# A change to a kernel

A Trainium2 kernel in Tile for eight cores. Each change is traced through the code before it is run; then its result is given, and at the end why.

## The inputs

From the reference program:

~~~python
kernel_name = 'mk_early_fusion_d1_tok_img1024_r4_6f1664'
~~~

The reference program's inputs, by name, type and shape, before any split over the cores:

~~~text
x: bfloat16 [16, 512, 256, 4]
txt: bfloat16 [16, 128, 256]
L0_tok_weight: bfloat16 [256, 4]
L0_tok_weighted_sum: bfloat16 [256, 256]
L0_attn_Wq: bfloat16 [256, 256]
L0_attn_bq: bfloat16 [256]
L0_attn_Wk: bfloat16 [256, 256]
L0_attn_bk: bfloat16 [256]
L0_attn_Wv: bfloat16 [256, 256]
L0_attn_bv: bfloat16 [256]
L0_attn_Wo: bfloat16 [256, 256]
L0_attn_bo: bfloat16 [256]
L0_ffn_sim_matrix: bfloat16 [256, 16]
L0_ffn_gates: bfloat16 [16]
L0_ffn_q_proj: bfloat16 [16, 256, 128]
L0_ffn_k_proj: bfloat16 [16, 256, 128]
L0_ffn_v_proj: bfloat16 [16, 256, 128]
L0_ffn_o_proj: bfloat16 [16, 128, 256]
~~~

## The kernel

This version passes the check below.

~~~python
import numpy as np
from concourse import bass, mybir
from concourse.libnrt import PhysicalAddress, get_dma_mask_from_physical, logical_to_physical_core_id
from concourse.masks import make_identity
ACT = mybir.ActivationFunctionType
OP = mybir.AluOpType
AX = mybir.AxisListType
F32 = mybir.dt.float32
BF = mybir.dt.bfloat16
CORES = ("core_a", "core_b", "hbm")
NB = 2
NT = 5
P = 128
def input_shard_spec():
    return {"x": (CORES, None, None, None), "txt": (CORES, None, None)}
def kernel(tc, ins, outs):
    nc = tc.nc
    out = outs[0]
    x, txt = ins["x"], ins["txt"]
    recv = nc.dram_tensor("recv", [8 * NB, NT * P, 256], BF)
    wdr = nc.dram_tensor("wdr", [NB * NT, 16 * P], BF)
    with tc.sbuf_pool(name="const", bufs=1) as cp, tc.sbuf_pool(name="work", bufs=2) as wp, \
            tc.psum_pool(name="ps", bufs=2) as pp:
        def two_k(name):
            return wp.tile([P, 1024], BF, name=name, tag="pT", bufs=13)
        def four_k(name):
            return wp.tile([P, 2048], BF, name=name, tag="wb", bufs=7)
        def bank2():
            return pp.tile([P, 2, 512], F32, tag="s", name="s")
        def acc():
            return pp.tile([P, 512], F32, tag="acc", name="acc", bufs=1)
        def mbank():
            return pp.tile([P, 512], F32, tag="m", name="m", bufs=2)
        def tbank(shape, dt=BF):
            return pp.tile(shape, dt, tag="t", name="t", bufs=1)
        xs = {(b, t): two_k(f"x{b}{t}") for b in range(NB) for t in range(4)}
        txts = cp.tile([P, NB, 256], BF, name="txts")
        stage = four_k("stage")
        ws_n = stage[:, 0:512].rearrange("p (h i) -> p h i", h=2)
        wbc = stage[:, 512:1536]
        wnat = four_k("wnat")
        wn = {n: wnat[:, 512 * i:512 * i + 512].rearrange("p (h i) -> p h i", h=2) for i, n in enumerate("qkvo")}
        def load_x(b, t):
            nc.sync.dma_start(out=xs[b, t][:], in_=x[b, t * P:(t + 1) * P, :, :].rearrange("p i d -> p (i d)"))
        def load_w(n):
            nc.scalar.dma_start(out=wn[n], in_=ins[f"L0_attn_W{n}"][:, :].rearrange("(h p) i -> p h i", p=P))
        ident = cp.tile([P, P], BF, name="ident")
        make_identity(nc, ident[:])
        nc.sync.dma_start(out=ws_n, in_=ins["L0_tok_weighted_sum"][:, :].rearrange("(h p) i -> p h i", p=P))
        nc.scalar.dma_start(out=wbc, in_=ins["L0_tok_weight"][:, :].rearrange("o d -> (o d)").partition_broadcast(P))
        load_x(0, 0)
        load_w("o")
        load_x(0, 1)
        bv = cp.tile([P, 2], BF, name="bv")
        nc.scalar.dma_start(out=bv[:], in_=ins["L0_attn_bv"][:].rearrange("(h p) -> p h", p=P))
        bo = cp.tile([P, 256], BF, name="bo")
        nc.scalar.dma_start(out=bo[:], in_=ins["L0_attn_bo"][:].partition_broadcast(P))
        load_x(0, 2)
        nc.scalar.dma_start(out=txts[:], in_=txt[:, :, :].rearrange("b p c -> p b c"))
        load_x(0, 3)
        for n in "qkv":
            load_w(n)
        brow = wp.tile([P, 8, P], BF, name="brow", tag="xw", bufs=5)[0:1, :, :].rearrange("p a c -> p (a c)").rearrange("p (n h d) -> p n h d", n=2, d=32)
        nc.vector.memset(brow[:, 0, :, :], 0.0)
        nc.vector.memset(brow[:, 1, :, :], 1.0)
        for n in range(2):
            nc.sync.dma_start(out=brow[:, n, :, 0:16], in_=ins["L0_attn_b" + "qk"[n]][:].rearrange("(o h d) -> o h d", o=1, d=16))
        for t in range(4):
            load_x(1, t)
        sim = cp.tile([P, 2, 16], BF, name="sim")
        nc.sync.dma_start(out=sim[:], in_=ins["L0_ffn_sim_matrix"][:, :].rearrange("(p h) e -> p h e", p=P))
        gt = cp.tile([P, 16], BF, name="gt")
        nc.sync.dma_start(out=gt[:], in_=ins["L0_ffn_gates"][:].partition_broadcast(P))
        wq, wk, wv = (cp.tile([P, 16, 2, 128], BF, name=f"moe_{n}") for n in "qkv")
        wo = cp.tile([P, 16, 256], BF, name="moe_o")
        for n, w in (("q", wq), ("k", wk), ("v", wv)):
            nc.sync.dma_start(out=w[:], in_=ins[f"L0_ffn_{n}_proj"][:, :, :].rearrange("e (p h) c -> p e h c", p=P))
        nc.sync.dma_start(out=wo[:], in_=ins["L0_ffn_o_proj"][:, :, :].rearrange("e h c -> h e c"))
        onesf = cp.tile([P, P], F32, name="onesf")
        nc.vector.memset(onesf[:], 1.0)
        mj = cp.tile([P, 4], F32, name="mj")
        nc.vector.memset(mj[:], 0.0)
        for j in range(4):
            nc.vector.memset(mj[32 * j:32 * j + 32, j:j + 1], 1.0)
        mhalf = cp.tile([P, 16], F32, name="mhalf")
        nc.gpsimd.memset(mhalf[:], -0.5)
        io16 = cp.tile([P, 16], F32, name="io16")
        nc.gpsimd.iota(io16[:], pattern=[[1, 16]], base=0, channel_multiplier=0, allow_small_or_imprecise_dtypes=True)
        warm = pp.tile([P, 512], F32, tag="acc", name="warm", bufs=1)
        wsrc = two_k("wsrc")
        nc.vector.memset(wsrc[:, 0:512], 0.0)
        for _ in range(16):
            nc.tensor.matmul(warm[:], lhsT=wsrc[:, 0:P], rhs=wsrc[:, 0:512], start=True, stop=True)
        def transposed(src, dst_view, eng):
            ps = tbank([P, 2, 2, P])
            for ch in range(2):
                for oh in range(2):
                    nc.tensor.transpose(ps[:, ch, oh, :], src[:, oh, ch * P:(ch + 1) * P], ident[:])
            eng(dst_view, ps)
        wc = four_k("wc")[:].rearrange("p (a d o) -> p a d o", a=2, d=4)
        wsT = cp.tile([P, 2, 256], BF, name="wsT")
        transposed(ws_n, wsT, lambda d, ps: nc.vector.tensor_copy(d[:], ps[:].rearrange("p a b c -> p a (b c)")))
        wbv = wbc.rearrange("p (o d) -> p d o", d=4)
        for ih in range(2):
            for d in range(4):
                nc.vector.tensor_mul(wc[:, ih, d, :], wsT[:, ih, :], wbv[:, d, :])
        wqkT = [cp.tile([P, 2, 16, 32], BF, name=f"w{n}T") for n in "qk"]
        for w in wqkT:
            nc.vector.memset(w[:, :, :, 16:32], 0.0)
        wvT = cp.tile([P, 2, 256], BF, name="wvT")
        woT = cp.tile([P, 2, 256], BF, name="woT")
        bqkf = cp.tile([P, 2, 4], F32, name="bqkf")
        b2 = cp.tile([P, 256], F32, name="b2")
        simf = cp.tile([P, 2, 16], F32, name="simf")
        sn = cp.tile([P, 2, 16], BF, name="sn")
        snn = cp.tile([P, 16], F32, name="snn")
        sig = cp.tile([P, 16], F32, name="sig")
        hb = cp.tile([P, NB, NT, 256], F32, name="hb")
        xn1T = cp.tile([P, NB, 2, NT * P], BF, name="xn1T")
        qkT = cp.tile([P, NB, 2, 4, NT * P], BF, name="qkT")
        qT, kT = (qkT[:, :, n, :, :] for n in range(2))
        v = cp.tile([P, NB, NT, 16, 17], BF, name="v")
        nc.gpsimd.memset(v[:, :, :, :, 16:17], 1.0)
        neg = cp.tile([P, P], F32, name="neg")
        nc.gpsimd.memset(neg[:], 0.0)
        nc.gpsimd.affine_select(out=neg[:], in_=neg[:], compare_op=OP.is_ge, fill=-1e30, base=0, pattern=[[-1, P]], channel_multiplier=1)
        h2 = cp.tile([P, NB, NT, 256], F32, name="h2")
        sums = cp.tile([P, NB, NT, 16], F32, name="sums")
        fq = cp.tile([P, NB, NT * P], BF, name="fq")
        fk = cp.tile([P, NB, NT * P], BF, name="fk")
        fv = cp.tile([P, NB, NT, P], BF, name="fv")
        outs_sb = cp.tile([P, NB, NT, 256], BF, name="outs_sb")
        redoing = [False]
        def wt_(shape, dt, name, bufs=2):
            if redoing[0]:
                return wp.tile(shape, dt, name=name + "_r", bufs=1)
            return wp.tile(shape, dt, name=name, bufs=bufs)
        def norm_tile(src, dst, norm=False):
            st = wt_([P, 6], F32, name="st", bufs=4)
            mv = wt_([P, 2], F32, name="mv", bufs=4)
            va = wt_([P, 2], F32, name="va", bufs=4)
            rs = wt_([P, 2], F32, name="rs", bufs=4)
            nc.vector.bn_stats(st[:], src)
            nc.vector.bn_aggr(mv[:], st[:])
            n = 1 + norm
            nc.vector.tensor_scalar(va[:, 0:1], mv[:, 1:2], 1e-5, None, op0=OP.add)
            if norm:
                nc.vector.tensor_scalar(va[:, 1:2], mv[:, 1:2], 256.0, 1e-36, op0=OP.mult, op1=OP.max)
            nc.gpsimd.tensor_tensor(rs[:, 0:n], va[:, 0:n], mhalf[:, 0:n], op=OP.pow)
            nc.vector.tensor_scalar(dst, src, mv[:, 0:1], rs[:, 0:1], op0=OP.subtract, op1=OP.mult)
            if norm:
                rn = wt_([P, 1], F32, name="rn", bufs=4)
                nc.vector.tensor_scalar(rn[:], rs[:, 1:2], va[:, 0:1], rs[:, 0:1], op0=OP.mult, op1=OP.mult)
                nc.vector.tensor_scalar(rn[:], rn[:], 1e12, None, op0=OP.min)
                return rn
        now = [0.0]
        done = {}
        free = {"s": [0.0, 0.0], "acc": [0.0], "t": [0.0], "m": [0.0, 0.0], "pT": [0.0] * 5, "wb": [0.0] * 4}
        act = [0.0]
        dve = [0.0]
        def mm(out_, lhsT, rhs, start, stop):
            n = 1
            for d in rhs.shape[1:]:
                n *= d
            nc.tensor.matmul(out_, lhsT=lhsT, rhs=rhs, start=start, stop=stop)
            now[0] += max(n, 64) / 1950.0 + 0.003
        def tp(out_, in_):
            nc.tensor.transpose(out_, in_, ident[:])
            now[0] += P / 1950.0 + 0.003
        def take(tag):
            free[tag].sort()
            return free[tag].pop(0)
        def give(tag, after=0.0, n=1):
            free[tag] += [now[0] + after] * n
        def on_act(cost):
            act[0] = max(act[0], now[0] + 0.25) + cost
            return act[0] - now[0]
        def on_dve(cost, start=0.2):
            dve[0] = max(dve[0], now[0] + start) + cost
            return dve[0] - now[0] + 0.1
        def ready_at(w):
            t = 0.0
            for item in w:
                if isinstance(item, float):
                    t = max(t, item)
                elif isinstance(item, tuple) or item == "prep":
                    if item not in done:
                        return None
                    t = max(t, done[item])
                else:
                    if not free[item]:
                        return None
                    t = max(t, min(free[item]))
            return t
        def run(procs):
            procs = [[g, ()] for g in procs]
            while procs:
                best, first = None, None
                for p in procs:
                    t = ready_at(p[1])
                    if t is None:
                        continue
                    if t <= now[0]:
                        best = p
                        break
                    if first is None or t < first:
                        first = t
                if best is None:
                    assert first is not None, [p[1] for p in procs]
                    now[0] = first
                    continue
                try:
                    best[1] = tuple(next(best[0]))
                except StopIteration:
                    procs.remove(best)
        def after(us):
            return now[0] + us
        def prep():
            for n, dst in (("o", woT), ("q", wqkT[0]), ("k", wqkT[1]), ("v", wvT)):
                yield ["m"]
                take("m")
                ps = mbank()[:].bitcast(BF)[:, 0:512].rearrange("p (a b c) -> p a b c", a=2, b=2)
                for ch in range(2):
                    for oh in range(2):
                        tp(ps[:, ch, oh, :], wn[n][:, oh, ch * P:(ch + 1) * P])
                for ch in range(2):
                    if n in "qk":
                        nc.scalar.copy(dst[:, ch, :, 0:16], ps[:, ch, :, :].rearrange("p a (h d) -> p (a h) d", d=16))
                    else:
                        nc.scalar.copy(dst[:, ch, :], ps[:, ch, :, :].rearrange("p a c -> p (a c)"))
                give("m", on_act(0.5))
                if n == "o":
                    yield ["acc", act[0] + 0.1]
                    take("acc")
                    ps = acc()
                    for ch in range(2):
                        mm(ps[:, 0:256], bv[:, ch:ch + 1].to_broadcast([P, P]), woT[:, ch, :], ch == 0, ch == 1)
                    nc.vector.tensor_add(b2[:], ps[:, 0:256], bo[:])
                    done[("b2",)] = now[0]
                    give("acc", on_dve(0.35))
                    yield ["acc"]
                    take("acc")
                    ps = acc()
                    for n in range(2):
                        for g in range(4):
                            mm(ps[:, 4 * n + g:4 * n + g + 1], brow[0:1, n, 4 * g:4 * g + 4, :].rearrange("p a c -> p (a c)"),
                               brow[0:1, 1, 0, 31:32], True, True)
                    nc.vector.tensor_copy(bqkf[:].rearrange("p a b -> p (a b)"), ps[:, 0:8])
                    give("acc", on_dve(0.1))
            done["prep"] = after(on_act(0.0))
        def prep_router():
            nc.vector.tensor_mul(simf[:], sim[:], sim[:])
            yield ["acc"]
            take("acc")
            ps = acc()
            for ch in range(2):
                mm(ps[:, 0:16], onesf[:], simf[:, ch, :], ch == 0, ch == 1)
            nc.vector.tensor_scalar(snn[:], ps[:, 0:16], 1e-24, None, op0=OP.max)
            give("acc", on_dve(0.1))
            nc.gpsimd.tensor_tensor(snn[:], snn[:], mhalf[:], op=OP.pow)
            nc.vector.tensor_mul(sn[:], sim[:], snn[:].unsqueeze(1).to_broadcast([P, 2, 16]))
            nc.scalar.activation(sig[:], gt[:], ACT.Tanh, scale=0.5)
            nc.vector.tensor_scalar(sig[:], sig[:], 0.5, 0.5, op0=OP.mult, op1=OP.add)
            done[("router",)] = after(4.0)
        def tok(b, t):
            if t < 4:
                tag = "t" if b else "s"
                yield [tag]
                take(tag)
                pt = tbank([P, 8, P])[:] if b else pp.tile([P, 2048], BF, tag="s", name="sx")[:, 0:1024].rearrange("p (a c) -> p a c", a=8)
                xv = xs[b, t][:].rearrange("p (h i d) -> p h d i", h=2, d=4)
                for ih in range(2):
                    for d in range(4):
                        tp(pt[:, ih * 4 + d, :], xv[:, ih, d, :])
                xT = wp.tile([P, 8, P], BF, name="xT", tag="xw", bufs=5)
                nc.scalar.copy(xT[:, 0:4, :], pt[:, 0:4, :])
                nc.vector.tensor_copy(xT[:, 4:8, :], pt[:, 4:8, :])
                lat = max(on_act(0.5), on_dve(0.35))
                give(tag, lat)
                give("pT")
                yield ["m", after(lat), ("b2",)]
                take("m")
                ph = mbank()
                for k in range(8):
                    mm(ph[:, 0:256], xT[:, k, :], wc[:, k // 4, k % 4, :], k == 0, k == 7)
                h = ph[:, 0:256]
            else:
                yield [("b2",)]
                h = txts[:, b, :]
            xn = wp.tile([P, 256], BF, name="xn1", bufs=4)
            norm_tile(h, xn[:])
            on_dve(0.5)
            dve[0] += 0.5
            lat = on_dve(0.5) + 0.4
            nc.vector.tensor_add(hb[:, b, t, :], h, b2[:])
            if t < 4:
                give("m", on_dve(0.35))
            yield ["t", after(lat)]
            take("t")
            pt = tbank([P, 2, P])
            for ch in range(2):
                tp(pt[:, ch, :], xn[:, ch * P:(ch + 1) * P])
            nc.scalar.copy(xn1T[:, b, :, t * P:(t + 1) * P], pt[:])
            lat = on_act(0.3)
            give("t", lat)
            done["tok", b, t] = after(lat)
            if b == 1 and all(("tok", b, i) in done for i in range(NT)):
                give("wb")
        def qkv(b):
            yield ["prep"] + [("tok", b, t) for t in range(NT)]
            for n in range(2):
                for g in range(4):
                    yield ["s"]
                    take("s")
                    ps = bank2()
                    pf = ps[:].rearrange("p a c -> p (a c)")
                    for lo, hi in ((0, 512), (512, 640)):
                        for ch in range(2):
                            mm(pf[:, lo:hi], wqkT[n][:, ch, 4 * g:4 * g + 4, :].rearrange("p a c -> p (a c)"), xn1T[:, b, ch, lo:hi], ch == 0, ch == 1)
                    dst = (qT, kT)[n][:, b, g, :]
                    nc.scalar.activation(dst, pf[:, 0:640], ACT.Identity, bias=bqkf[:, n, g:g + 1])
                    lat = on_act(0.7)
                    give("s", lat)
            for t in range(NT):
                yield ["m"]
                take("m")
                ps = mbank()
                for ch in range(2):
                    mm(ps[:, 0:256], xn1T[:, b, ch, t * P:(t + 1) * P], wvT[:, ch, :], ch == 0, ch == 1)
                nc.vector.tensor_copy(v[:, b, t, :, 0:16], ps[:, 0:256].rearrange("p (h d) -> p h d", d=16))
                give("m", on_dve(0.35))
            done["q", b] = after(0.8)
        def true_max(b):
            for qt in range(NT):
                nk = (qt + 1) * P
                mx = wp.tile([P, 4, 4, 32], BF, name="mx", bufs=1)
                nc.vector.memset(mx[:], 0.0)
                for h in range(16):
                    g, j = h // 4, h % 4
                    qh = wp.tile([P, P], BF, name="qh")
                    nc.vector.tensor_scalar(qh[:], qT[:, b, g, qt * P:nk], mj[:, j:j + 1], None, op0=OP.mult)
                    ps = bank2()
                    pf = ps[:].rearrange("p a c -> p (a c)")
                    for lo, hi in ((0, min(nk, 512)), (512, nk)):
                        if lo < hi:
                            nc.tensor.matmul(pf[:, lo:hi], lhsT=qh[:], rhs=kT[:, b, g, lo:hi], start=True, stop=True)
                    nc.vector.tensor_add(pf[:, nk - P:nk], pf[:, nk - P:nk], neg[:])
                    nc.vector.tensor_reduce(mx[:, g, j, 16:17], pf[:, 0:nk], axis=AX.X, op=OP.max, negate=True)
                pt = tbank([P, 4, P])
                for g in range(4):
                    nc.tensor.transpose(pt[:, g, :], mx[:, g, :, :].rearrange("p a c -> p (a c)"), ident[:])
                nc.vector.tensor_add(qT[:, b, :, qt * P:nk], qT[:, b, :, qt * P:nk], pt[:])
        def checked(b):
            yield [("sum", b, t) for t in range(NT)] + ["acc"]
            take("acc")
            ps = acc()
            mn = wp.tile([P, 2], F32, name="mn")
            ok = wp.tile([P, 1], F32, name="ok")
            sm = sums[:, b, :, :].rearrange("p t h -> p (t h)")
            nc.vector.tensor_reduce(mn[:, 0:1], sm, axis=AX.X, op=OP.max)
            nc.vector.tensor_reduce(mn[:, 1:2], sm, axis=AX.X, op=OP.min)
            nc.vector.tensor_scalar(ok[:], mn[:, 0:1], 1e30, None, op0=OP.is_lt)
            nc.vector.scalar_tensor_tensor(ok[:], in0=mn[:, 1:2], scalar=1e-30, in1=ok[:], op0=OP.is_gt, op1=OP.mult)
            mm(ps[:, 0:1], onesf[:], ok[:], True, True)
            fl = wp.tile([P, 1], mybir.dt.int32, name="fl")
            nc.vector.tensor_scalar(fl[:], ps[:, 0:1], P - 0.5, None, op0=OP.is_gt)
            give("acc", 2.0)
            yield [after(2.0), ("proj", b), "acc"]
            safe = nc.values_load(fl[0:1, 0:1], min_val=0, max_val=1)
            with tc.If(safe < 1):
                keep = now[0], act[0], dve[0], dict(free), dict(done)
                now[0] = act[0] = dve[0] = 0.0
                free.update({"s": [0.0, 0.0], "acc": [0.0], "t": [0.0], "m": [0.0, 0.0], "pT": [0.0] * 5, "wb": [0.0] * NT})
                for k in [k for k in done if len(k) > 2 and k[1] == b and k[0] in ("exp", "w", "sum")]:
                    del done[k]
                redoing[0] = True
                true_max(b)
                run([scores(b)] + [chain(b, t) for t in range(NT)])
                run([moe(b)])
                redoing[0] = False
                now[0], act[0], dve[0], old, olddone = keep
                free.update(old)
                done.clear()
                done.update(olddone)
            done["moe", b] = after(0.3)
        pT = {}
        def scores(b):
            yield [("q", b)]
            for qt in range(NT):
                qz = wp.tile([P, 4, 4, P], BF, name="qz", bufs=2)
                for j in range(4):
                    nc.vector.tensor_scalar(qz[:, :, j, :], qT[:, b, :, qt * P:(qt + 1) * P], mj[:, j:j + 1], None, op0=OP.mult)
                lat = on_dve(1.1)
                if qt == 0:
                    yield [after(lat)]
                units = [(kt, gp) for kt in reversed(range(qt + 1)) for gp in range(2)]
                if redoing[0]:
                    units.sort(key=lambda u: u[1])
                for kt, gp in units:
                    yield ["s", "pT"]
                    take("s")
                    take("pT")
                    ps = bank2()
                    for gg in range(2):
                        g = 2 * gp + gg
                        mm(ps[:, gg, :], kT[:, b, g, kt * P:(kt + 1) * P], qz[:, g, :, :].rearrange("p j q -> p (j q)"), True, True)
                    dst = (wp.tile([P, 1024], BF, name="pTr", tag="xw", bufs=5) if redoing[0] else two_k("pT"))[:]
                    pT[b, qt, gp, kt] = dst.rearrange("p (g j q) -> p g j q", g=2, j=4)
                    nc.scalar.activation(dst, ps[:].rearrange("p a c -> p (a c)"), ACT.Exp, scale=0.25)
                    if kt == qt:
                        nc.gpsimd.affine_select(out=dst, in_=dst, compare_op=OP.is_ge, fill=0.0, base=0,
                                                pattern=[[0, 8], [1, P]], channel_multiplier=-1)
                    give("s", on_act(0.91) + 0.1)
                    if kt == (qt if redoing[0] and qt == 0 else 0):
                        done["exp", b, qt, gp] = act[0] + (1.3 if qt == 0 else 0.2)
        wb = {}
        xT2 = {}
        def chain(b, t):
            yield [("exp", b, t, 0), "acc"]
            take("acc")
            po = acc()
            pv = po[:, 0:272].rearrange("p (h d) -> p h d", d=17)
            for h in range(16):
                for kt in range(t + 1):
                    mm(pv[:, h, :], pT[b, t, h // 8, kt][:, h // 4 % 2, h % 4, :], v[:, b, kt, h, :], kt == 0, kt == t)
                if h % 8 == 7:
                    give("pT", 0.1, t + 1)
                if h % 4 == 3 and h < 15:
                    yield [("exp", b, t, 1)] if h == 7 else []
            rc = wt_([P, 16, 1], F32, name="rc")
            nc.vector.reciprocal(rc[:], pv[:, :, 16:17])
            nc.vector.tensor_copy(sums[:, b, t, :].unsqueeze(2), pv[:, :, 16:17])
            done["sum", b, t] = after(0.8)
            at = wt_([P, 256], BF, name="at")
            nc.vector.tensor_mul(at[:].rearrange("p (h d) -> p h d", d=16), pv[:, :, 0:16], rc[:].to_broadcast([P, 16, 16]))
            lat = on_dve(0.5)
            give("acc", lat)
            yield [after(lat), "t"]
            take("t")
            pt = tbank([P, 2, P])
            for ch in range(2):
                tp(pt[:, ch, :], at[:, ch * P:(ch + 1) * P])
            aT = wt_([P, 2, P], BF, name="aT")
            nc.vector.tensor_copy(aT[:], pt[:])
            lat = on_dve(0.2)
            give("t", lat)
            yield [after(lat), "acc"]
            take("acc")
            ph = acc()
            for ch in range(2):
                mm(ph[:, 0:256], aT[:, ch, :], woT[:, ch, :], ch == 0, ch == 1)
            nc.vector.tensor_add(h2[:, b, t, :], ph[:, 0:256], hb[:, b, t, :])
            give("acc", on_dve(0.35))
            xn = wt_([P, 256], BF, name="xn2")
            n2 = norm_tile(h2[:, b, t, :], xn[:], norm=True)
            on_dve(0.6)
            yield [after(on_dve(0.6, 2.0)), "t"]
            take("t")
            pt = tbank([P, 2, P])
            xv = xn[:].rearrange("p (c h) -> p h c", h=2)
            for ch in range(2):
                tp(pt[:, ch, :], xv[:, ch, :])
            xT = xT2[b, t] = xT2[b, t] if redoing[0] else wp.tile([P, 2, P], BF, name="xn2T", bufs=10)
            nc.vector.tensor_copy(xT[:], pt[:])
            lat = on_dve(0.2)
            give("t", lat)
            yield [after(lat), "acc", ("router",)]
            take("acc")
            pl = acc()
            for ch in range(2):
                mm(pl[:, 0:16], xT[:, ch, :], sn[:, ch, :], ch == 0, ch == 1)
            lg = wt_([P, 16], F32, name="lg")
            nc.vector.scalar_tensor_tensor(lg[:], in0=pl[:, 0:16], scalar=n2[:], in1=sig[:], op0=OP.mult, op1=OP.subtract)
            give("acc", on_dve(0.15))
            m8 = wt_([P, 8], F32, name="m8")
            i8 = wt_([P, 8], mybir.dt.uint32, name="i8")
            nc.vector.max_with_indices(m8[:], i8[:], lg[:])
            ie = wt_([P, 2], F32, name="ie")
            nc.vector.tensor_copy(ie[:], i8[:, 0:2])
            fb = wt_([P, 16], F32, name="fb")
            f2 = wt_([P, 16], F32, name="f2")
            nc.vector.tensor_scalar(f2[:], io16[:], ie[:, 1:2], None, op0=OP.is_equal)
            nc.vector.scalar_tensor_tensor(fb[:], in0=io16[:], scalar=ie[:, 0:1], in1=f2[:], op0=OP.is_equal, op1=OP.add)
            ia = wt_([P, 1], F32, name="ia")
            nc.vector.tensor_scalar(ia[:], m8[:, 0:1], 0.0, None, op0=OP.is_le)
            mk = wt_([P, 16], F32, name="mk")
            nc.vector.tensor_scalar(mk[:], lg[:], 0.0, None, op0=OP.is_gt)
            nc.vector.scalar_tensor_tensor(mk[:], in0=fb[:], scalar=ia[:], in1=mk[:], op0=OP.mult, op1=OP.add)
            gm = wt_([P, 1], F32, name="gm")
            nc.vector.tensor_scalar(gm[:], m8[:, 0:1], 0.0, -1.0, op0=OP.max, op1=OP.mult)
            nc.vector.tensor_scalar(lg[:], lg[:], 0.0, None, op0=OP.max)
            nc.scalar.activation(lg[:], lg[:], ACT.Exp, bias=gm[:])
            ws = wt_([P, 1], F32, name="ws")
            we = wt_([P, 16], F32, name="we")
            nc.vector.scalar_tensor_tensor(we[:], in0=lg[:], scalar=1.0, in1=mk[:], op0=OP.mult, op1=OP.mult, accum_out=ws[:])
            nc.vector.reciprocal(ws[:], ws[:])
            wbf = wt_([P, 16], BF, name="wbf", bufs=10)
            nc.vector.tensor_scalar(wbf[:], we[:], ws[:], None, op0=OP.mult)
            on_dve(1.0)
            yield [after(on_dve(0.3, 2.8) + 0.3), "t", "wb"]
            take("t")
            take("wb")
            pw = tbank([16, P])
            tp(pw[:], wbf[:])
            wt = wt_([16, P], BF, name="wt")
            nc.vector.tensor_copy(wt[:], pw[:])
            give("t", on_dve(0.15))
            i = b * NT + t
            nc.sync.dma_start(out=wdr[i, :].rearrange("(e t) -> e t", e=16), in_=wt[:])
            w = wb[b, t] = wb[b, t] if redoing[0] else four_k("wb")[:].rearrange("p (e t) -> p e t", e=16)
            nc.sync.dma_start(out=w.rearrange("p e t -> p (e t)"), in_=wdr[i, :].partition_broadcast(P))
            done["w", b, t] = after(8.5)
        def moe(b):
            if b and not redoing[0]:
                yield [("moe", 0)]
            for t in range(NT):
                yield [("w", b, t)]
                w = wb[b, t]
                xT = xT2[b, t]
                xw = []
                for i in range(4):
                    xw.append(wp.tile([P, 4, 2, P], BF, name="xw", bufs=5))
                    (nc.gpsimd if i == 3 else nc.vector).tensor_mul(xw[i][:], xT[:].unsqueeze(1).to_broadcast([P, 4, 2, P]), w[:, 4 * i:4 * i + 4, :].unsqueeze(2).to_broadcast([P, 4, 2, P]))
                yield [after(on_dve(1.8))]
                for n, wt in enumerate((wq, wk, wv)):
                    yield ["m"]
                    take("m")
                    ps = mbank()
                    for i in range(32):
                        if i % 8 == 0 and i:
                            yield []
                        a, m = wt[:, i // 2, i % 2, :], xw[i // 8][:, i // 2 % 4, i % 2, :]
                        if n == 2:
                            a, m = m, a
                        mm(ps[:, 0:P], a, m, i == 0, i == 31)
                    dst = fv[:, b, t, :] if n == 2 else (fq, fk)[n][:, b, t * P:(t + 1) * P]
                    nc.scalar.copy(dst, ps[:, 0:P])
                    give("m", 0.6)
            done["proj", b] = after(0.6)
        sc = float(1.0 / np.sqrt(128.0))
        def ffn(b, t):
            yield [("moe", b), "s"]
            take("s")
            ps = bank2()
            pf = ps[:].rearrange("p a c -> p (a c)")
            for lo, hi in ((0, 512), (512, 640)):
                mm(pf[:, lo:hi], fq[:, b, t * P:(t + 1) * P], fk[:, b, lo:hi], True, True)
            m = wp.tile([P, 1], F32, name="fm")
            nc.vector.tensor_reduce(m[:], pf[:, 0:640], axis=AX.X, op=OP.max)
            nc.vector.tensor_scalar(m[:], m[:], -sc, None, op0=OP.mult)
            pr = wp.tile([P, 640], BF, name="pr")
            rsum = wp.tile([P, 1], F32, name="rsum", bufs=4)
            nc.scalar.activation(pr[:], pf[:, 0:640], ACT.Exp, scale=sc, bias=m[:], accum_out=rsum[:])
            nc.vector.reciprocal(rsum[:], rsum[:])
            lat = on_dve(0.8) + 0.9
            give("s", lat)
            yield [after(lat + 0.1), "t"]
            take("t")
            pt = tbank([P, NT, P])
            for kt in range(NT):
                tp(pt[:, kt, :], pr[:, kt * P:(kt + 1) * P])
            fpT = wp.tile([P, NT, P], BF, name="fpT")
            nc.scalar.copy(fpT[:], pt[:])
            give("t", 1.1)
            yield [after(1.2), "acc"]
            take("acc")
            po = acc()
            for kt in range(NT):
                mm(po[:, 0:P], fv[:, b, kt, :], fpT[:, kt, :], kt == 0, kt == NT - 1)
            oT = wp.tile([P, P], BF, name="oT")
            nc.scalar.copy(oT[:], po[:, 0:P])
            give("acc", 0.6)
            ow = []
            for i in range(2):
                ow.append(wp.tile([P, 8, P], BF, name="ow", bufs=3))
                (nc.gpsimd if i else nc.vector).tensor_mul(ow[i][:], oT[:].unsqueeze(1).to_broadcast([P, 8, P]), wb[b, t][:, 8 * i:8 * i + 8, :])
            give("wb", 2.0)
            on_dve(0.6, 0.6)
            yield [after(2.0), "m"]
            take("m")
            pe = mbank()
            for e in range(16):
                mm(pe[:, 0:256], ow[e // 8][:, e % 8, :], wo[:, e, :], e == 0, e == 15)
                if e % 4 == 3 and e < 15:
                    yield []
            nc.vector.scalar_tensor_tensor(outs_sb[:, b, t, :], in0=pe[:, 0:256], scalar=rsum[:], in1=h2[:, b, t, :], op0=OP.mult, op1=OP.add)
            give("m", 0.8)
            nc.sync.dma_start(out=out[b, t * P:(t + 1) * P, :], in_=outs_sb[:, b, t, :])
            done["out", b, t] = now[0]
        def routes(arm, r):
            base = arm.logical - arm.logical % 8
            dst = logical_to_physical_core_id(base, arm.node_id_4)
            mask = get_dma_mask_from_physical(logical_to_physical_core_id(base + r, arm.node_id_4), dst)
            return [i for i in range(16) if mask >> i & 1][:4], PhysicalAddress.from_phys(dst, node_id=arm.node_id_4)
        def send(c, s, b, t0, t1):
            for arm in tc.SwitchCoreId([mybir.EngineType.Pool], n=128):
                r = arm.logical % 8
                if r:
                    eng, pa = routes(arm, r)
                    c.remote_dma(recv[r * NB + b, t0 * P:t1 * P, :].rearrange("(t p) c -> p t c", p=P),
                                 outs_sb[:, b, t0:t1, :], remote_sem=c.sems[s], pid=pa.pnc, routing_id=pa.rid,
                                 dma_engine_mask=sum(1 << i for i in eng))
                elif s == 0:
                    c.wait_entry_barrier(synchronizes=[recv[:, :, :]])
        def collect(c, pieces):
            for arm in tc.SwitchCoreId([mybir.EngineType.Pool, mybir.EngineType.SP], n=128):
                for s, b, t0, t1 in pieces if arm.logical % 8 == 0 else ():
                    c.wait_inc(c.sems[s], sum(len(routes(arm, r)[0]) for r in range(1, 8)), acquire=[recv[:, :, :]])
                    tok = slice(t0 * P, t1 * P)
                    nc.sync.dma_start(out=out[:, :, :].rearrange("(r b) t c -> r b t c", b=NB)[1:8, b, tok, :],
                                      in_=recv[:, :, :].rearrange("(r b) t c -> r b t c", b=NB)[1:8, b, tok, :])
        def sends(c, s_, b, t0, t1):
            yield [("out", b, t) for t in range(t0, t1)]
            send(c, s_, b, t0, t1)
            done["sent", s_] = after(6.0)
        def collects(c, pieces):
            yield [("sent", p[0]) for p in pieces]
            collect(c, pieces)
        with tc.collective(replica_groups=[list(range(8))], sems=5, shared_outs=[recv[:, :, :]]) as c:
            with tc.manual_schedule(engines={mybir.EngineType.PE}):
                procs = [tok(0, t) for t in (0, 1, 2, 3, 4)] + [prep(), qkv(0), scores(0)]
                procs += [tok(1, t) for t in range(NT)] + [qkv(1), prep_router(), scores(1)]
                procs += [chain(b, t) for b in range(NB) for t in range(NT)]
                procs += [checked(0), moe(0)] + [ffn(0, t) for t in range(NT)] + [sends(c, 0, 0, 0, NT), checked(1), moe(1), collects(c, [(0, 0, 0, NT)])]
                procs += [ffn(1, t) for t in range(NT)]
                procs += [sends(c, t, 1, 0 if t == 1 else t, t + 1) for t in range(1, NT)]
                run(procs)
            collect(c, [(t, 1, 0 if t == 1 else t, t + 1) for t in range(1, NT)])
~~~

## The check

Each version is built for the chip and then run in the instruction-level simulator with its race detector on. The run must end, and the outputs must be finite and agree with the reference within bounds. A version can fail by a data race, a semaphore race, a deadlock, NaN or inf, wrong values, a read of memory that it has not written, or a refusal by the build. The simulator fills memory that was never written with NaN and refuses most reads of bytes that still belong to an earlier tile. Tile gives a tile its slot at its first write; tiles of one tag take their slots in the order in which the code first writes them, while other ready work may be reordered; a deadlock over slots is found when the kernel is built.

## Change 1, to the kernel above

~~~diff
--- before.py
+++ after.py
@@ -135,18 +135,21 @@
             if redoing[0]:
                 return wp.tile(shape, dt, name=name + "_r", bufs=1)
             return wp.tile(shape, dt, name=name, bufs=bufs)
-        def norm_tile(src, dst, norm=False):
+        def norm_stats(src, norm=False):
             st = wt_([P, 6], F32, name="st", bufs=4)
             mv = wt_([P, 2], F32, name="mv", bufs=4)
             va = wt_([P, 2], F32, name="va", bufs=4)
             rs = wt_([P, 2], F32, name="rs", bufs=4)
             nc.vector.bn_stats(st[:], src)
             nc.vector.bn_aggr(mv[:], st[:])
-            n = 1 + norm
             nc.vector.tensor_scalar(va[:, 0:1], mv[:, 1:2], 1e-5, None, op0=OP.add)
             if norm:
                 nc.vector.tensor_scalar(va[:, 1:2], mv[:, 1:2], 256.0, 1e-36, op0=OP.mult, op1=OP.max)
+            n = 1 + norm
             nc.gpsimd.tensor_tensor(rs[:, 0:n], va[:, 0:n], mhalf[:, 0:n], op=OP.pow)
+            return mv, va, rs
+        def norm_apply(src, dst, stats, norm=False):
+            mv, va, rs = stats
             nc.vector.tensor_scalar(dst, src, mv[:, 0:1], rs[:, 0:1], op0=OP.subtract, op1=OP.mult)
             if norm:
                 rn = wt_([P, 1], F32, name="rn", bufs=4)
@@ -288,10 +291,10 @@
                 yield [("b2",)]
                 h = txts[:, b, :]
             xn = wp.tile([P, 256], BF, name="xn1", bufs=4)
-            norm_tile(h, xn[:])
-            on_dve(0.5)
-            dve[0] += 0.5
-            lat = on_dve(0.5) + 0.4
+            stats = norm_stats(h)
+            yield [after(on_dve(0.55) + 0.8)]
+            norm_apply(h, xn[:], stats)
+            lat = on_dve(0.5, 0.0) + 0.1
             nc.vector.tensor_add(hb[:, b, t, :], h, b2[:])
             if t < 4:
                 give("m", on_dve(0.35))
@@ -452,9 +455,10 @@
             nc.vector.tensor_add(h2[:, b, t, :], ph[:, 0:256], hb[:, b, t, :])
             give("acc", on_dve(0.35))
             xn = wt_([P, 256], BF, name="xn2")
-            n2 = norm_tile(h2[:, b, t, :], xn[:], norm=True)
-            on_dve(0.6)
-            yield [after(on_dve(0.6, 2.0)), "t"]
+            stats = norm_stats(h2[:, b, t, :], norm=True)
+            yield [after(on_dve(0.65) + 0.9)]
+            n2 = norm_apply(h2[:, b, t, :], xn[:], stats, norm=True)
+            yield [after(on_dve(0.6, 0.0) + 0.1), "t"]
             take("t")
             pt = tbank([P, 2, P])
             xv = xn[:].rearrange("p (c h) -> p h c", h=2)
@@ -489,15 +493,16 @@
             gm = wt_([P, 1], F32, name="gm")
             nc.vector.tensor_scalar(gm[:], m8[:, 0:1], 0.0, -1.0, op0=OP.max, op1=OP.mult)
             nc.vector.tensor_scalar(lg[:], lg[:], 0.0, None, op0=OP.max)
+            yield [after(on_dve(1.1) + 0.1)]
             nc.scalar.activation(lg[:], lg[:], ACT.Exp, bias=gm[:])
+            yield [after(on_act(0.2) + 0.15)]
             ws = wt_([P, 1], F32, name="ws")
             we = wt_([P, 16], F32, name="we")
             nc.vector.scalar_tensor_tensor(we[:], in0=lg[:], scalar=1.0, in1=mk[:], op0=OP.mult, op1=OP.mult, accum_out=ws[:])
             nc.vector.reciprocal(ws[:], ws[:])
             wbf = wt_([P, 16], BF, name="wbf", bufs=10)
             nc.vector.tensor_scalar(wbf[:], we[:], ws[:], None, op0=OP.mult)
-            on_dve(1.0)
-            yield [after(on_dve(0.3, 2.8) + 0.3), "t", "wb"]
+            yield [after(on_dve(0.5, 0.0) + 0.1), "t", "wb"]
             take("t")
             take("wb")
             pw = tbank([16, P])
@@ -510,6 +515,7 @@
             w = wb[b, t] = wb[b, t] if redoing[0] else four_k("wb")[:].rearrange("p (e t) -> p e t", e=16)
             nc.sync.dma_start(out=w.rearrange("p e t -> p (e t)"), in_=wdr[i, :].partition_broadcast(P))
             done["w", b, t] = after(8.5)
+        sc = float(1.0 / np.sqrt(128.0))
         def moe(b):
             if b and not redoing[0]:
                 yield [("moe", 0)]
@@ -534,10 +540,12 @@
                             a, m = m, a
                         mm(ps[:, 0:P], a, m, i == 0, i == 31)
                     dst = fv[:, b, t, :] if n == 2 else (fq, fk)[n][:, b, t * P:(t + 1) * P]
-                    nc.scalar.copy(dst, ps[:, 0:P])
-                    give("m", 0.6)
+                    if n == 0:
+                        nc.scalar.activation(dst, ps[:, 0:P], ACT.Copy, scale=sc)
+                    else:
+                        nc.scalar.copy(dst, ps[:, 0:P])
+                    give("m", on_act(0.2))
             done["proj", b] = after(0.6)
-        sc = float(1.0 / np.sqrt(128.0))
         def ffn(b, t):
             yield [("moe", b), "s"]
             take("s")
@@ -545,14 +553,13 @@
             pf = ps[:].rearrange("p a c -> p (a c)")
             for lo, hi in ((0, 512), (512, 640)):
                 mm(pf[:, lo:hi], fq[:, b, t * P:(t + 1) * P], fk[:, b, lo:hi], True, True)
-            m = wp.tile([P, 1], F32, name="fm")
-            nc.vector.tensor_reduce(m[:], pf[:, 0:640], axis=AX.X, op=OP.max)
-            nc.vector.tensor_scalar(m[:], m[:], -sc, None, op0=OP.mult)
+            m = wp.tile([P, 1], F32, name="fm", bufs=4)
+            nc.vector.tensor_reduce(m[:], pf[:, 0:640], axis=AX.X, op=OP.max, negate=True)
             pr = wp.tile([P, 640], BF, name="pr")
             rsum = wp.tile([P, 1], F32, name="rsum", bufs=4)
-            nc.scalar.activation(pr[:], pf[:, 0:640], ACT.Exp, scale=sc, bias=m[:], accum_out=rsum[:])
-            nc.vector.reciprocal(rsum[:], rsum[:])
-            lat = on_dve(0.8) + 0.9
+            yield [after(on_dve(0.75) + 0.1)]
+            nc.scalar.activation(pr[:], pf[:, 0:640], ACT.Exp, bias=m[:], accum_out=rsum[:])
+            lat = on_act(0.75)
             give("s", lat)
             yield [after(lat + 0.1), "t"]
             take("t")
@@ -561,30 +568,34 @@
                 tp(pt[:, kt, :], pr[:, kt * P:(kt + 1) * P])
             fpT = wp.tile([P, NT, P], BF, name="fpT")
             nc.scalar.copy(fpT[:], pt[:])
-            give("t", 1.1)
-            yield [after(1.2), "acc"]
+            lat = on_act(0.65)
+            give("t", lat)
+            yield [after(lat + 0.1), "acc"]
             take("acc")
             po = acc()
             for kt in range(NT):
                 mm(po[:, 0:P], fv[:, b, kt, :], fpT[:, kt, :], kt == 0, kt == NT - 1)
             oT = wp.tile([P, P], BF, name="oT")
             nc.scalar.copy(oT[:], po[:, 0:P])
-            give("acc", 0.6)
+            lat = on_act(0.2)
+            give("acc", lat)
+            yield [after(lat + 0.05)]
             ow = []
             for i in range(2):
                 ow.append(wp.tile([P, 8, P], BF, name="ow", bufs=3))
                 (nc.gpsimd if i else nc.vector).tensor_mul(ow[i][:], oT[:].unsqueeze(1).to_broadcast([P, 8, P]), wb[b, t][:, 8 * i:8 * i + 8, :])
             give("wb", 2.0)
-            on_dve(0.6, 0.6)
-            yield [after(2.0), "m"]
+            on_dve(0.6)
+            yield [after(0.9), "m"]
             take("m")
             pe = mbank()
             for e in range(16):
                 mm(pe[:, 0:256], ow[e // 8][:, e % 8, :], wo[:, e, :], e == 0, e == 15)
                 if e % 4 == 3 and e < 15:
                     yield []
+            nc.vector.reciprocal(rsum[:], rsum[:])
             nc.vector.scalar_tensor_tensor(outs_sb[:, b, t, :], in0=pe[:, 0:256], scalar=rsum[:], in1=h2[:, b, t, :], op0=OP.mult, op1=OP.add)
-            give("m", 0.8)
+            give("m", on_dve(0.5))
             nc.sync.dma_start(out=out[b, t * P:(t + 1) * P, :], in_=outs_sb[:, b, t, :])
             done["out", b, t] = now[0]
         def routes(arm, r):
@@ -617,7 +628,7 @@
             yield [("sent", p[0]) for p in pieces]
             collect(c, pieces)
         with tc.collective(replica_groups=[list(range(8))], sems=5, shared_outs=[recv[:, :, :]]) as c:
-            with tc.manual_schedule(engines={mybir.EngineType.PE}):
+            with tc.manual_schedule(engines={mybir.EngineType.PE, mybir.EngineType.DVE, mybir.EngineType.Activation}):
                 procs = [tok(0, t) for t in (0, 1, 2, 3, 4)] + [prep(), qkv(0), scores(0)]
                 procs += [tok(1, t) for t in range(NT)] + [qkv(1), prep_router(), scores(1)]
                 procs += [chain(b, t) for b in range(NB) for t in range(NT)]
~~~

### Trace

1. The hunks, in order.
 - `norm_tile` becomes `norm_stats` and `norm_apply`. Tiles `st`, `mv`, `va`, `rs`, `rn` come from `wt_`: 4 slots, or one slot of `..._r` in a redo.
 - `tok`: a yield now stands between stats and apply, with an `m` bank held for t < 4.
 - `chain`: one yield between stats and apply, and two more around the router's `Exp` (`lg`, `mk`, `gm`).
 - `sc` moves above `moe`. `fq` is scaled at evacuation, and `m` gets the release time `on_act(0.2)`.
 - `ffn`: `negate=True` on the max, no scale in `Exp`, `fm` with 4 slots, the reciprocal moved late, new yields.
 - `manual_schedule` covers PE, DVE and Activation instead of PE alone.

2. Arithmetic of `moe` and `ffn`. Is the softmax unchanged? `fq` holds sc·q, so the scores arrive scaled. The negated maximum is the bias, and `Exp` has scale 1. `rsum` is first read as a reciprocal in the final `scalar_tensor_tensor`, just after `nc.vector.reciprocal(rsum[:], rsum[:])`. `Copy` reads PSUM and writes bf16 to SBUF, which the Trainium skill allows ScalarE. The values hold up to bf16 rounding.

3. `norm_apply` takes `mv, va, rs` from the tuple, and `rn` reads `rs[:, 1:2]`, which `n = 1 + norm` fills. No unwritten read appears.

4. What does the last hunk alter? DVE and Activation now execute in the order in which `run` resumes the generators. Suppose a DVE write needs a slot whose last reader stands later on DVE. It can no longer be overtaken by that reader. The new yields let another generator come between a tile's write and its last read, so where both stand on one engine whose order is now fixed, the slot count must cover the generators in that window.

5. `tok`, first pass: can five `mv` be live? For t < 4 an `m` bank is held from the projection past the apply, and there are two. `tok(0,4)` and `tok(1,4)` add two. That is 4 against 4 slots. Chains come later, in small numbers; no overflow is shown here.

6. The redo: `return wp.tile(shape, dt, name=name + "_r", bufs=1)`. Now `mv_r` and `rs_r` have one slot. `bn_aggr` writes `mv_r`; `norm_apply` reads it after a yield of about 2 us of model time. Can chain t+1 run `norm_stats` inside that window? Building emits this `tc.If` body whatever the flag's run-time value, so the order must be traced: `run([scores(b)] + [chain(b, t) for t in range(NT)])`, with the clock at 0.

7. First trips. `qz` gives 1.4. Each score unit costs 0.53 on PE and 0.91 on ACT.
 - Chain 0 starts its `pv` at 4.63, finishes near 5.83 and gives `acc` for 6.63. Its transposes are at 6.63; then it waits for `acc`.
 - Chain 1 takes `acc` at 6.77 and gives it for about 9.79.
 - Chain 0's `ph` is at 9.79. Its `norm_stats` follows at 10.06 and its apply is due at 12.26.
 - Chain 1's `aT` is written at 10.73 and it wants `acc` from 11.56. But chain 2 has ("exp", b, 2, 0) at 10.97 and takes the free `acc` at 11.40.
 - Chain 0's apply at 12.26 therefore comes before any other stats. No clash yet.

8. Middle trip. Chain 2 holds `acc` over `yield [("exp", b, t, 1)]` until about 16.33.
 - Chain 0's `pl` goes at 16.69, and chain 1's `ph` and stats at 17.21 to 17.48 with apply due at 20.41.
 - Chain 2 writes `aT` at 16.90 and is ready for `acc` at 18.51.
 - Chain 1's addition returned `acc` for 18.86, and chain 3's first exponentials are due at 18.43. So chain 2, which stands before chain 3 in the list, takes `acc` at 18.86.
 - Chain 1 applies near 20.41, transposes, and waits for `acc` with its `pl`. Chain 2's `ph` and stats come before that apply.

9. `acc` comes free at 18.86. Two chains are now queued.
 - Chain 2 has been ready since 18.51, chain 3 since 18.43.
 - `run` resumes the first ready generator in its list, and chain 2 stands before chain 3.
 - At 18.86 chain 2 runs `ph` and, on the same resume, `norm_stats`. `acc` is due at 19.86. The yield `after(on_dve(0.65) + 0.9)` ends at about 21.41.
 - At 19.13 chain 2 has emitted its stats. They stand there with chain 1's apply still about 1.3 away.
 Chain 4 ranks behind chain 3.

10. Does the `aT` write of chain 2 itself block? It needs chain 1's `ph` to read the single `aT_r`. That matmul stands on PE and waits only for an `acc` slot released by chain 0's earlier DVE read. It closes without a cycle.

11. Does step 9's order block? Chain 2's `nc.vector.bn_aggr(mv[:], st[:])` needs the single `mv_r` slot. Chain 1 still has to read it in `nc.vector.tensor_scalar(dst, src, mv[:, 0:1], rs[:, 0:1], ...)`, emitted later on the same DVE. With DVE kept in emitted order, the write waits for the release, the release for the later instruction, and that instruction for the write. No other engine can break this, and `rs_r` has the same shape. In the passing code stats and apply were emitted in one resume, so no other chain could come between them.

12. Remaining places. `lg_r`, `mk_r` and `gm_r` also have one slot and now span two yields; another chain's router could enter there, with the same kind of cycle. On the first pass `lg` has 2 slots and chains are spaced by several microseconds of scores, so three at once is unlikely. Space grows only by two extra `fm` slots.

13. Weighing. The arithmetic and operands stand. The fault is the one-slot `mv_r`/`rs_r` of the redo, held across the new yield while DVE order is fixed. It depends on modelled times, but the margin in step 9 is wide, and the cycle exists when the kernel is built, whether or not the redo is taken. The forecast is a slot deadlock found by the build.

Verdict before the run: it deadlocks (chance of passing: 10 in 100).

### Result

The version deadlocked.

~~~text
concourse.bass_interp.DeadlockException: Deadlock detected!
Tile mv_r_3694 (needed by I-3698, InstBNStatsAggregate from kernel.py::144) is waiting for a slot of tag 'mv_r' (without tag= or offset=, a tile's tag is its name) of pool 'work' (bufs=1); all of that tag's slots are held by mv_r_3673.
If the tiles on a line above must be live at the same time, raise bufs= for their tag or give some of them another tag.
Core 0, ins I-3699, InstTensorScalarPtr from kernel.py::145 deadlocked waiting for instruction I-3698, InstBNStatsAggregate from kernel.py::144 to complete in instruction I-3699
Core 0, ins I-3700, InstTensorScalarPtr from kernel.py::147 deadlocked waiting for instruction I-3698, InstBNStatsAggregate from kernel.py::144 to complete in instruction I-3700
Core 0, ins I-3700, InstTensorScalarPtr from kernel.py::147 deadlocked waiting for instruction I-3699, InstTensorScalarPtr from kernel.py::145 to start in instruction I-3700
Core 0, ins I-3701, InstTensorTensor from kernel.py::149 deadlocked waiting for instruction I-3700, InstTensorScalarPtr from kernel.py::147 to complete in instruction I-3701
Core 0, ins I-3701, InstTensorTensor from kernel.py::149 deadlocked waiting for instruction I-3699, InstTensorScalarPtr from kernel.py::145 to complete in instruction I-3701
Core 0, ins I-3704, InstTensorScalarPtr from kernel.py::501 deadlocked waiting for instruction I-3700, InstTensorScalarPtr from kernel.py::147 to start in instruction I-3704
Core 0, ins I-3705, InstReciprocal from kernel.py::502 deadlocked waiting for instruction I-3704, InstTensorScalarPtr from kernel.py::501 to complete in instruction I-3705
Core 0, ins I-3707, InstTensorScalarPtr from kernel.py::504 deadlocked waiting for instruction I-3704, InstTensorScalarPtr from kernel.py::501 to complete in instruction I-3707
Core 0, ins I-3707, InstTensorScalarPtr from kernel.py::504 deadlocked waiting for instruction I-3705, InstReciprocal from kernel.py::502 to complete in instruction I-3707
[cut]
~~~

## Trying a fix

Steps 9 and 11 found it: I-3698 (line 144) needs mv_r_3694 while mv_r_3673 holds the single slot; I-3699 to I-3707 queue behind it before the cut. Redo chains must run one at a time, covering every `_r` tag. `rsum` likewise needs five slots for five `ffn` generators.

~~~diff
--- before.py
+++ after.py
@@ -420,5 +420,5 @@
         xT2 = {}
         def chain(b, t):
-            yield [("exp", b, t, 0), "acc"]
+            yield [("exp", b, t, 0), "acc"] + ([("w", b, t - 1)] if redoing[0] and t else [])
             take("acc")
             po = acc()
@@ -557,5 +557,5 @@
             nc.vector.tensor_reduce(m[:], pf[:, 0:640], axis=AX.X, op=OP.max, negate=True)
             pr = wp.tile([P, 640], BF, name="pr")
-            rsum = wp.tile([P, 1], F32, name="rsum", bufs=4)
+            rsum = wp.tile([P, 1], F32, name="rsum", bufs=NT)
             yield [after(on_dve(0.75) + 0.1)]
             nc.scalar.activation(pr[:], pf[:, 0:640], ACT.Exp, bias=m[:], accum_out=rsum[:])
~~~

In a redo each chain now starts after the previous one has emitted its last reader of every `_r` tile. Old "w" entries are deleted first, and scores, limited to five `pT` slots, can still feed the next chain, so the generators cannot starve. The extra `rsum` slot adds about 32 bytes per partition to a nearly full SBUF. The remaining risk is another slot cycle in the first pass or `ffn` that this deadlock hid, or a refusal for space. Chance of passing: 72 in 100.

The patched version passed the check.

The pass confirms the patched version as a whole; it was not run on a chip. The patch cures the cycle and gives up the overlap between redo chains. "Redo chains must run one at a time" is too strong: emitting `norm_stats` and `norm_apply` in one resume during a redo would also close this window. "`rsum` likewise needs five slots" is unproven: no message names `rsum`, and that edit was not tested alone.

## Why change 1 failed

The deciding rule comes from the code and the message: with DVE order fixed as emitted, a DVE write that needs a tag's only slot cannot wait for a reader emitted later on DVE. In the first kernel both halves of `norm_tile` were emitted in one resume and DVE order was not fixed. The added `("w", b, t - 1)` works because `done["w", b, t]` is set on the chain's last line, and the redo deletes the old "w" keys first.

On a chip. The build stops while the instructions are being ordered, so no program exists and nothing reaches a chip.

The trace in hindsight. The verdict was right, and by the reported cause: steps 9 and 11 put a second chain's `bn_aggr` ahead of the first chain's apply on `mv_r`.

Step 11, "`rs_r` has the same shape", is false: `rs` is written by `nc.gpsimd.tensor_tensor`, so the waiting instruction is on Pool and DVE is free to reach the earlier chain's apply. The tile that does share the shape is `va_r`, written on DVE and read again for `rn`. Step 13 repeats `rs_r`.

Step 12 lists `gm_r` among the tiles that span two yields and for "the same kind of cycle". It spans only the first yield, and its last reader is the `Exp` on Activation, so that DVE cycle does not form; `lg_r` and `mk_r` do fit. The patch closes both by serialising the redo; their failure was not run.

Step 12's "unlikely" for the first pass was a guess. The patched version leaves the chains and `tok` unchanged in that pass, and its pass settles the guess for this check, and step 5's count too.

To carry over. When a yield stands between a tile's write and its last read, both on an engine whose order is fixed, count how many generators can stand in the window and compare with the smallest slot count of the tag, including a rarely taken redo path that drops it to one.
